# A change to a kernel

A Trainium2 kernel in raw Bass. Each change is traced through the code before it is run; then its result is given, and at the end why.

## The inputs

From the reference program:

~~~python
kernel_name = 'mk_seq_postln_d1_jaxref_r4_6ea101'
~~~

The reference program's inputs, by name, type and shape:

~~~text
L0_attn_u: float32 [1, 4096, 512]
L0_attn_W_in: float32 [512, 2320]
L0_attn_conv_w: float32 [4, 1280]
L0_attn_conv_b: float32 [1280]
L0_attn_dt_bias: float32 [16]
L0_attn_A_log: float32 [16]
L0_attn_D: float32 [16]
L0_attn_norm_scale: float32 [1024]
L0_attn_W_out: float32 [1024, 512]
L0_ffn_W_up: float32 [2048, 512]
L0_ffn_b_up: float32 [2048]
L0_ffn_W_down: float32 [256, 2048]
L0_ffn_b_down: float32 [256]
L0_ffn_W_q: float32 [1024, 256]
L0_ffn_keys: float32 [8, 64, 2, 64]
L0_ffn_down_embed: float32 [4096, 256]
L0_ffn_up_embed: float32 [4096, 512]
~~~

## The kernel

This version passes the check below. Parts that the changes do not touch are left out, as marked.

~~~python
from contextlib import ExitStack
import numpy as np
import concourse.bass as bass
from concourse import mybir
F32 = mybir.dt.float32
U32 = mybir.dt.uint32
ALU = mybir.AluOpType
ACT = mybir.ActivationFunctionType
AX = mybir.AxisListType
P = 128
T = 4096
D = 512
DI = 1024
NS = 128
NH = 16
HD = 64
TAPS = 4
CONV = DI + 2 * NS
DPROJ = 2 * DI + 2 * NS + NH
DC = 2048
DP = 256
EH = 8
TOP = 8
NK = 64
HALF = 64
NE = NK * NK
ROW = DP + D
NT = T // P
KD = D // P
KC = CONV // P
KX = DI // P
PARTS = 3
KU = DC // P
DMA_SCRATCH = 8192
KP = DP // P
RING = 13
PICKS = EH * TOP
NG = 2 * EH
DTB = 8
EPS = 1e-5
BANK = 512
BUFS = 4
GROUPS = ("DD", "PPPD", "DD", "DDD", "PPD", "DDD", "PD", "DDD", "PDDD", "DDD", "DDD", "PDDD", "PDD", "PPPD", "PP", "PD", "PPPPD", "D", "PDD", "PPPPD", "D", "DD")
NEW = 4
LAG = 2
NGRP = len(GROUPS)
FIRST = [sum(len(x) for x in GROUPS[:g]) for g in range(NGRP + 1)]
KINDS = "".join(GROUPS)
PE_ROWS = [k for k in range(PICKS) if KINDS[k] == "P"]
DVE_ROWS = [k for k in range(PICKS) if KINDS[k] == "D"]
NPR = len(PE_ROWS)
assert FIRST[NGRP] == PICKS and FIRST[NEW] < RING
def rows_of(g, kind):
    return [k for k in range(FIRST[g], FIRST[g + 1]) if KINDS[k] == kind]
def build(nc, uT, u, W_in, W_out, W_upT, W_downT, W_q, keysT, embed, consts, iota8, conv_w, conv_b,
          dt_bias, A_log, D_cols, norm_cols, b_up, b_down, out):
    with ExitStack() as ctx:
        def sb(name, shape, dt=F32):
            return ctx.enter_context(nc.sbuf_tensor(name, shape, dt))
        def sem(name):
            return ctx.enter_context(nc.semaphore(name))
# ... lines 62 to 67 left out
        ident, later, upto, ones = (cst[:, n, :] for n in range(4))
# ... lines 69 to 75 left out
        small = sb("small", [P, 3, NH])
        steps = sb("steps", [P, NT, NH])
# ... lines 78 to 82 left out
        h1 = sb("h1", [P, 2, BANK])
        xc = sb("xc", [P, KC, P])
        zs = sb("zs", [P, DI])
        cur = sb("cur", [P, 2, NH])
        decay = sb("decay", [P, 3, NH])
        seg = sb("seg", [P, NH, P])
        bcb = sb("bcb", [P, 2, P])
        xdt = sb("xdt", [P, DI])
        xdec = sb("xdec", [P, DI])
        state = sb("state", [P, DI])
        x1 = sb("x1", [P, D])
        st6 = sb("st6", [P, 6])
        mv = sb("mv", [P, 2])
        sm = sb("sm", [P, 8])
# ... lines 97 to 107 left out
        raised = sb("raised", [P, EH, TOP])
        coef = sb("coef", [P, PICKS])
        scaled = sb("scaled", [P, BUFS, D])
        turned = sb("turned", [P, D])
        st6b = sb("st6b", [P, 6])
        mvb = sb("mvb", [P, 2])
        smb = sb("smb", [P, 2])
        uT_v = ut[:, :].rearrange("p (k c) -> p k c", k=KD)
        prob_v = prob[:, :, :].rearrange("p n k -> p (n k)")
        ixy = v1[:, :, :].rearrange("p (b n) k -> p b (n k)", b=2)
# ... lines 118 to 122 left out
        u_tok = zs[:, D:DI]
        x1T = zs[:, 0:D].rearrange("p (k c) -> p k c", k=KD)
        hT = zs[:, D + DP:DI].rearrange("p (k c) -> p k c", k=KP)
        allsc = xdt[:, 0:BANK].rearrange("p (n c) -> p n c", n=EH)
        hot = xdt[:, :].rearrange("p (g k a) -> p g k a", g=NG, a=TOP)
        x1_new = xdt[:, 0:D]
        total, obuf = acc[:, 0, :], acc[:, 1, :]
        bank = [ctx.enter_context(nc.psum_tensor(f"bank{n}", [P, BANK], F32)) for n in range(8)]
        Z_BANKS, SEG_BANKS, XT_BANKS, MISC, YOFF_BANKS = (0, 2), (4, 1, 0, 2), (4, 1), 0, (2, 0)
        Y_BANKS, ST_BANKS, YT_BANKS, OP, XBC_BANKS = (6, 7), (4, 1), (2, 0), 6, (7, 2, 0)
        X1T, UP_BANKS, DOWN, HT, SIM_BANKS, SUM, BACK = 6, (4, 1, 7, 2), 6, 6, (7, 6), 5, 2
        running = bank[3]
        XR_BANKS = (4, 1, 4)
        stage = ring[:, :, :].rearrange("p a b -> p (a b)")
        WQ_END = NG * DP + NG * NK
# ... lines 138 to 150 left out
        out_done = sem("out_done")
# ... lines 152 to 160 left out
            sem(n) for n in ("hist_ok", "raw_ok", "tap_ok", "xc_ok", "z_ok", "am_ok", "e_ok", "dec_ok"))
        xr_mm, xr_ok, skip_ok = sem("xr_mm"), sem("xr_ok"), sem("skip_ok")
        h1_copied, h1_turned = sem("h1_copied"), sem("h1_turned")
        yT_ok, sq_ok, rms_ok, ln_ok, x1T_ok, h1_ok, hT_ok, exp_ok, hcur_ok, coef_ok, scaled_ok, turned_ok, ln2_ok, saved_ok = (
            sem(n) for n in ("yT_ok", "sq_ok", "rms_ok", "ln_ok", "x1T_ok", "h1_ok", "hT_ok", "exp_ok", "hcur_ok",
                             "coef_ok", "scaled_ok", "turned_ok", "ln2_ok", "saved_ok"))
        cur_ok, conv_ok, cbm_ok, xdt_ok, g_ok, xdec_ok, yoff_ok, y_half, y_ok, dcy_ok, st_ok, rr_ok, bn_ok, x1_ok, h_ok = (
            sem(n) for n in ("cur_ok", "conv_ok", "cbm_ok", "xdt_ok", "g_ok", "xdec_ok", "yoff_ok", "y_half", "y_ok",
                             "dcy_ok", "st_ok", "rr_ok", "bn_ok", "x1_ok", "h_ok"))
        top1_ok, found_ok, pair_ok, top2_ok, pick_ok, ixy_ok, idx_ok, soft_ok, dot_ok, row_used, sum_ok, r2_ok, o_ok = (
            sem(n) for n in ("top1_ok", "found_ok", "pair_ok", "top2_ok", "pick_ok", "ixy_ok", "idx_ok", "soft_ok", "dot_ok",
# ... lines 172 to 174 left out
        def _(sp):
            def load_u_block(b):
                sp.dma_start(u_stage[b % 2], uT[b * DTB:(b + 1) * DTB].rearrange("t p (k c) -> p t k c", k=KD))\
                    .then_inc(ublk_in[b % 2], 16)
            sp.dma_start(wq_stage, W_q.rearrange("(g n) c -> n g c", n=HALF)).then_inc(wq_in, 16)
            sp.dma_start(key_stage, keysT).then_inc(wq_in, 16)
            load_u_block(0)
            sp.dma_start(ut[:, :], uT[0]).then_inc(ut_in, 16)
            sp.wait_ge(keyw_mm, 4)
            sp.wait_ge(dt_mm, 2)
            load_u_block(1)
            for b in range(2, NT // DTB):
                sp.wait_ge(dt_mm, 2 * b - 2)
                load_u_block(b)
            sp.wait_ge(y_ok, 2)
            sp.dma_start(u_tok, u[0]).then_inc(utok_in, 16)
            def load_ut(i):
                sp.wait_ge(z_mm, 2 * i)
                sp.dma_start(ut[:, :], uT[bass.ds(i, 1)].rearrange("t p c -> p (t c)")).then_inc(ut_in, 16)
            def load_u(i):
                sp.wait_ge(y_ok, 2 * i + 2)
                sp.dma_start(u_tok, u[bass.ds(i, 1)].rearrange("t p c -> p (t c)")).then_inc(utok_in, 16)
            def store(t):
                sp.wait_ge(o_ok, t + 1)
                sp.dma_start(out[bass.ds(t, 1)].rearrange("t p c -> p (t c)"), obuf).then_inc(out_done, 16)
            load_ut(1)
            load_u(1)
            load_ut(2)
            for i in range(2, NT - 1):
                load_u(i)
                load_ut(i + 1)
                store(i - 2)
            load_u(NT - 1)
            store(NT - 3)
            store(NT - 2)
            store(NT - 1)
            sp.wait_ge(out_done, 16 * NT + 16)
        @block.gpsimd
        def _(pool):
            pool.memset(epsc[:, :], EPS).then_inc(zeroed, 1)
            pool.memset(smb[:, :], 0.0).then_inc(out_done, 16)
            pool.memset(state[:, :], 0.0).then_inc(zeroed, 1)
            pool.memset(raw[:, :, 0:TAPS - 1], 0.0).then_inc(zeroed, 1)
            def gathers(t, half, first):
                pool.wait_ge(idx_ok, t + 1)
                for k in range(PICKS):
                    j, of = (k - RING, t) if k >= RING else (max(range(k, PICKS, RING)), t - 1)
                    if k >= RING or not first:
                        if j in PE_ROWS:
                            pool.wait_ge(scaled_ok, NPR * of + PE_ROWS.index(j) + 1)
                        else:
                            pool.wait_ge(row_used, len(DVE_ROWS) * of + DVE_ROWS.index(j) + 1)
                    pool.indirect_dma_start(
                        out=ring[:, k % RING, :], out_offset=None, in_=embed,
                        in_offset=bass.IndirectOffsetOnAxis(ap=idx[:, half, k:k + 1], axis=0))\
                        .then_inc(row_in[k % RING], 16)
            gathers(0, 0, True)
            for j in range(0, (NT - 2) // 2):
                gathers(2 * j + 1, 1, False)
                gathers(2 * j + 2, 0, False)
            gathers(NT - 1, 1, False)
        @block.tensor
        def _(pe):
# ... lines 238 to 257 left out
            def turn_dt(b):
                pe.wait_ge(dt_copied, 2 * b + 2)
                for j in range(DTB):
                    at = dt_stage[j // (DTB // 2)]
                    col = j % (DTB // 2) * P
                    m = pe.transpose(bank[dt_banks[0]][:, j * NH:(j + 1) * NH], at[0:NH, col:col + P],
                                     ident[0:NH, 0:NH])
                m.then_inc(dt_turned, 1)
# ... lines 266 to 294 left out
            def z_proj(i, b):
                if b == 0:
                    pe.wait_ge(tap_ok, PARTS * (i + 1))
                for k in range(KD):
                    m = pe.matmul(bank[Z_BANKS[b]][:, :], uT_v[:, k, :], w_in[:, k, b * BANK:(b + 1) * BANK],
                                  start=(k == 0), stop=(k == KD - 1))
                m.then_inc(z_mm, 1)
            def step_sums(i, b):
                if b >= 2:
                    pe.wait_ge(z_ok, 2 * i + b - 1)
                pe.wait_ge(am_ok, 4 * i + b + 1)
                pe.matmul(bank[SEG_BANKS[b]][:, :], later, seg[:, 4 * b:4 * b + 4, :],
                          start=True, stop=True).then_inc(seg_mm, 1)
            def turn_x(i):
# ... lines 309 to 315 left out
                pe.wait_ge(e_ok, 4 * i + 3)
                pe.transpose(bank[MISC][:, 0:P], xc[:, KX, :], ident)
                pe.matmul(bank[MISC][:, P:2 * P], xc[:, KX, :], xc[:, KX + 1, :], start=True, stop=True)
                pe.matmul(bank[MISC][:, 2 * P:2 * P + NH], upto, cur[:, 1, :], start=True, stop=True)
                pe.matmul(bank[MISC][:, 2 * P + NH:2 * P + 2 * NH], later, cur[:, 1, :], start=True, stop=True)
                pe.matmul(bank[MISC][:, 3 * P:3 * P + NH], ones, cur[:, 1, :], start=True, stop=True)\
                    .then_inc(cb_mm, 1)
            def y_off(i, first):
                if first:
                    pe.wait_ge(zeroed, 3)
                else:
                    pe.wait_ge(st_ok, 2 * i)
                pe.wait_ge(e_ok, 4 * i + 4)
                for b in range(2):
                    if b == 1:
                        pe.wait_ge(dec_ok, 4 * i + 4)
                    m = pe.matmul(bank[YOFF_BANKS[b]][:, :], xc[:, KX + 1, :], state[:, b * BANK:(b + 1) * BANK],
                                  start=True, stop=True)
                m.then_inc(yoff_mm, 1)
# ... lines 335 to 352 left out
            def state_in(i):
                pe.wait_ge(dec_ok, 4 * i + 4)
                for b in range(2):
                    pe.wait_ge(xdec_ok, 2 * i + b + 1)
                    pe.matmul(bank[ST_BANKS[b]][:, :], btok, xdec[:, b * BANK:(b + 1) * BANK],
                              start=True, stop=True).then_inc(st_mm, 1)
            def turn_y(i):
                pe.wait_ge(y_ok, 2 * i + 2)
                for c in range(KX):
                    m = pe.transpose(bank[YT_BANKS[c // 4]][:, (c % 4) * P:(c % 4 + 1) * P], y[:, c * P:(c + 1) * P],
                                     ident)
                    if c % 4 == 3:
                        m.then_inc(yT_mm, 1)
            def out_proj(i, first, b):
                if first and b == 0:
                    pe.wait_ge(const_made, KX)
                pe.wait_ge(yT_ok, 2 * i + b + 1)
                for c in range(4 * b, 4 * b + 4):
                    m = pe.matmul(bank[OP][:, :], yT[:, c * P:(c + 1) * P], w_out[:, c, :],
                                  start=(c == 0), stop=(c == KX - 1))
                if b == 1:
                    m.then_inc(op_mm, 1)
            def turn_x1(i):
                pe.wait_ge(x1_ok, i + 1)
                for k in range(KD):
                    m = pe.transpose(bank[X1T][:, k * P:(k + 1) * P], x1_new[:, k * P:(k + 1) * P], ident)
                m.then_inc(x1T_mm, 1)
            def up_proj(i, b, first, ahead):
                if b == 0:
                    if first:
                        pe.wait_ge(w_up_in, 16)
                    pe.wait_ge(x1T_ok, i + 1)
                if b < 2:
                    pe.wait_ge(st_ok, 2 * i + b + 1)
                elif ahead:
                    pe.wait_ge(tap_ok, PARTS * (i + 1) + b - 1)
                for k in range(KD):
                    m = pe.matmul(bank[UP_BANKS[b]][:, :], x1T[:, k, :], w_up[:, k, b * BANK:(b + 1) * BANK],
                                  start=(k == 0), stop=(k == KD - 1))
                m.then_inc(h1_mm, 1)
            def turn_up(i, b):
                pe.wait_ge(h1_copied, 4 * i + b + 1)
                for c in range(4):
                    m = pe.transpose(bank[UP_BANKS[b]][:, c * P:(c + 1) * P], h1[:, b % 2, c * P:(c + 1) * P], ident)
                m.then_inc(h1_turned, 1)
# ... lines 398 to 407 left out
            def turn_h(i, ahead):
                pe.wait_ge(h_ok, i + 1)
                for c in range(KP):
                    m = pe.transpose(bank[HT][:, c * P:(c + 1) * P], h[:, c * P:(c + 1) * P], ident)
                m.then_inc(hT_mm, 1)
            def key_scores(i, b):
                if b == 0:
                    pe.wait_ge(hT_ok, i + 1)
                for c in range(KP):
                    m = pe.matmul(bank[SIM_BANKS[b]][:, :], hT[:, c, :], w_key[:, c, b * BANK:(b + 1) * BANK],
                                  start=(c == 0), stop=(c == KP - 1))
                m.then_inc(sim_mm, 1)
# ... lines 420 to 430 left out
            def turn_back(t):
                pe.wait_ge(turned_ok, t + 1)
                for c in range(KD):
                    m = pe.transpose(bank[BACK][:, c * P:(c + 1) * P], turned[:, c * P:(c + 1) * P], ident)
                m.then_inc(back_mm, 1)
            def tile(i, first, ahead):
                def old(*which):
                    for g in which:
                        if not first:
                            weighted(i - 1, g, False)
                def new(*which):
                    for g in which:
                        weighted(i, g, first)
# ... lines 444 to 534 left out
        def _(act):
# ... lines 536 to 549 left out
            def copy_dt(b):
                for half in range(2):
                    act.wait_ge(dt_mm, 2 * b + half + 1)
                    act.activation(dt_stage[half][0:NH, :], bank[dt_banks[half]][0:NH, :], ACT.Copy).then_inc(dt_copied, 1)
            def soft_parts(n):
                act.wait_ge(dt_raw, 1 if n == 0 else NT // DTB)
                act.activation(soft_buf[n][0].rearrange("p (t c) -> p t c", c=NH), steps[:, soft_tiles[n], :], ACT.Abs)\
                    .then_inc(dt_act, 1)
                act.wait_ge(dt_act, 2 * n + 1)
                act.activation(soft_buf[n][0], soft_buf[n][0], ACT.Exp, scale=-1.0).then_inc(dt_act, 1)
# ... lines 560 to 565 left out
            def coefs(t, g):
                if g == 0:
                    act.wait_ge(soft_ok, 4 * t + 4)
                act.wait_ge(dot_ok, NGRP * t + g + 1)
                for k in range(FIRST[g], FIRST[g + 1]):
                    m = act.activation(coef[:, k:k + 1], prob_v[:, k:k + 1], ACT.Silu, scale=zp[:, k:k + 1])
                m.then_inc(coef_ok, 1)
                mine = rows_of(g, "P")
                if mine:
                    act.wait_ge(coef_ok, NGRP * t + g + 1)
                for k in mine:
                    n = NPR * t + PE_ROWS.index(k)
                    if n >= BUFS:
                        act.wait_ge(row_pe, n - BUFS + 1)
                    act.activation(scaled[:, n % BUFS, :], ring[:, k % RING, DP:ROW], ACT.Copy, scale=coef[:, k:k + 1])\
                        .then_inc(scaled_ok, 1)
            def sum_out(t):
                act.wait_ge(row_pe, NPR * (t + 1))
                if t > 0:
                    act.wait_ge(back_mm, t)
                act.activation(turned[:, :], bank[SUM][:, :], ACT.Copy).then_inc(turned_ok, 1)
            def xbc_copy(i, part):
                if part == 0 and i > 0:
                    act.wait_ge(y_mm, i)
                act.wait_ge(xr_mm, 3 * i + part + 1)
                n = min(4, KC - 4 * part)
                act.activation(seg[:, 4 * part:4 * part + n, :],
                               bank[XR_BANKS[part]][:, 0:n * P].rearrange("p (a c) -> p a c", a=n), ACT.Copy)\
                    .then_inc(xr_ok, 1)
# ... lines 595 to 607 left out
            def conv_silu(i):
                act.wait_ge(conv_ok, PARTS * 3 * (i + 1))
                act.activation(xc[:, :, :], xc[:, :, :], ACT.Silu).then_inc(xc_ok, 1)
                act.activation(raw[:, :, 0:TAPS - 1], raw[:, :, P:P + TAPS - 1], ACT.Copy).then_inc(hist_ok, 1)
            def skip_term(i):
                act.wait_ge(xc_ok, i + 1)
                act.wait_ge(hist_ok, i + 1)
                for c in range(KX):
                    m = act.activation(xskip[:, c, :], xc[:, c, :], ACT.Copy, scale=dcol[:, c:c + 1])
                m.then_inc(skip_ok, 1)
            def masked_steps(i, which, first):
                act.wait_ge(cur_ok, 2 * i + 2)
                if not first:
                    act.wait_ge(hp_mm, i)
                for hh in which:
                    m = act.activation(seg[:, hh, :], upto, ACT.Copy, scale=cur[:, 1, hh:hh + 1])
                    if hh % 4 == 3:
                        m.then_inc(am_ok, 1)
            def gate(i, first, b):
                act.wait_ge(z_mm, 2 * i + b + 1)
                if b == 0 and not first:
                    act.wait_ge(sim_mm, 2 * i)
                act.activation(zs[:, b * BANK:(b + 1) * BANK], bank[Z_BANKS[b]][:, :], ACT.Silu).then_inc(z_ok, 1)
            def decays(i, first):
# ... lines 632 to 635 left out
                act.wait_ge(cb_mm, i + 1)
                act.activation(decay[:, 0, :], bank[MISC][:, 2 * P:2 * P + NH], ACT.Exp).then_inc(dec_ok, 1)
                act.activation(decay[:, 1, :], bank[MISC][:, 3 * P:3 * P + NH], ACT.Exp).then_inc(dec_ok, 1)
                act.activation(decay[:, 2, :], bank[MISC][:, 2 * P + NH:2 * P + 2 * NH], ACT.Exp).then_inc(dec_ok, 1)
# ... lines 640 to 644 left out
            def end_decay(i, which):
                act.wait_ge(xdt_ok, 2 * i + 2)
                act.wait_ge(dec_ok, 4 * i + 3)
                for hh in which:
                    m = act.activation(xdec[:, hh * HD:(hh + 1) * HD], xdt[:, hh * HD:(hh + 1) * HD], ACT.Copy,
                                       scale=decay[:, 2, hh:hh + 1])
                m.then_inc(xdec_ok, 1)
            def state_decay(i, which):
                act.wait_ge(yoff_mm, i + 1)
                act.wait_ge(dec_ok, 4 * i + 2)
                for hh in which:
                    m = act.activation(state[:, hh * HD:(hh + 1) * HD], state[:, hh * HD:(hh + 1) * HD], ACT.Copy,
                                       scale=decay[:, 1, hh:hh + 1])
                m.then_inc(dcy_ok, 1)
            def turn_y(i):
                for b in range(2):
                    act.wait_ge(yT_mm, 2 * i + b + 1)
                    if b == 0:
                        act.wait_ge(st_mm, 2 * i + 2)
                    act.activation(yT[:, b * BANK:(b + 1) * BANK], bank[YT_BANKS[b]][:, :], ACT.Identity).then_inc(yT_ok, 1)
            def gated_squares(i):
                act.wait_ge(yT_mm, 2 * i + 2)
                act.activation(y[:, :], y[:, :], ACT.Square, accum_out=sm[:, 0:1]).then_inc(sq_ok, 1)
            def gated_rms(i):
                act.wait_ge(sq_ok, i + 1)
                act.activation(sm[:, 1:2], sm[:, 0:1], ACT.Sqrt, scale=1.0 / DI, bias=epsc[:, :]).then_inc(rms_ok, 1)
            def deviation(i):
                act.wait_ge(bn_ok, 4 * i + 3)
                act.activation(sm[:, 3:4], mv[:, 1:2], ACT.Sqrt, bias=epsc[:, :]).then_inc(ln_ok, 1)
            def turn_x1(i):
                act.wait_ge(x1T_mm, i + 1)
                act.activation(x1T, bank[X1T][:, :].rearrange("p (a c) -> p a c", a=KD), ACT.Copy).then_inc(x1T_ok, 1)
            def up_copy(i, b):
                act.wait_ge(h1_mm, 4 * i + b + 1)
                if 4 * i + b >= 2:
                    act.wait_ge(h1_turned, 4 * i + b - 1)
                act.activation(h1[:, b % 2, :], bank[UP_BANKS[b]][:, :], ACT.Copy).then_inc(h1_copied, 1)
            def up_silu(i, b):
                act.wait_ge(h1_turned, 4 * i + b + 1)
                for c in range(4 * b, 4 * b + 4):
                    m = act.activation(h1T[:, c, :], bank[UP_BANKS[b]][:, (c % 4) * P:(c % 4 + 1) * P], ACT.Silu,
                                       bias=bup[:, c:c + 1])
                m.then_inc(h1_ok, 1)
            def turn_h(i):
                act.wait_ge(hT_mm, i + 1)
                act.activation(hT, bank[HT][:, 0:DP].rearrange("p (a c) -> p a c", a=KP), ACT.Copy).then_inc(hT_ok, 1)
            def soft_exp(i):
                act.wait_ge(soft_ok, 4 * i + 1)
                act.activation(raised[:, :, :], raised[:, :, :], ACT.Exp).then_inc(exp_ok, 1)
            def back_sqrt(t):
                act.wait_ge(sum_ok, 3 * t + 3)
                act.activation(smb[:, 0:1], mvb[:, 1:2], ACT.Sqrt, bias=epsc[:, :]).then_inc(ln2_ok, 1)
            def hand_over(i, first):
                act.wait_ge(h_ok, i + 1)
                if not first:
                    act.wait_ge(dot_ok, NGRP * i)
                act.activation(hcur[:, :], h[:, :], ACT.Copy).then_inc(hcur_ok, 1)
            def save_x1(i, first):
                act.wait_ge(x1_ok, i + 1)
                if not first:
                    act.wait_ge(row_used, len(DVE_ROWS) * i - len(DVE_ROWS) + 1)
                act.activation(x1[:, :], x1_new, ACT.Copy).then_inc(saved_ok, 1)
            def tile(i, first, ahead):
                def old(*which):
                    for g in which:
                        if not first:
                            coefs(i - 1, g)
                def new(*which):
                    for g in which:
                        coefs(i, g)
# ... lines 715 to 726 left out
                up_copy(i, 0)
                old(8)
                up_silu(i, 0)
                save_x1(i, first)
                up_copy(i, 1)
                up_silu(i, 1)
                up_copy(i, 2)
# ... lines 734 to 782 left out
                new(3)
                if ahead:
                    deviation(i + 1)
            for b in range(3):
                xbc_copy(0, b)
            for b in range(3):
                inputs(0, b)
# ... lines 790 to 805 left out
            deviation(0)
            copy_dt(3)
            soft_parts(1)
            tile(0, True, True)
            for i in range(1, NT - 1):
                tile(i, False, True)
            tile(NT - 1, False, False)
            for g in range(NEW, NGRP):
                coefs(NT - 1, g)
            sum_out(NT - 1)
            back_sqrt(NT - 1)
        @block.vector
        def _(dve):
            for c in range(2 * KP):
                dve.wait_ge(keyw_mm, c + 1)
# ... lines 821 to 823 left out
            def raw_dt(b):
                dve.wait_ge(dt_turned, b + 1)
                dve.tensor_tensor(steps[:, b * DTB:(b + 1) * DTB, :],
                                  bank[dt_banks[0]][:, 0:DTB * NH].rearrange("p (t n) -> p t n", n=NH),
                                  small[:, 0:1, :].to_broadcast([P, DTB, NH]), ALU.add).then_inc(dt_raw, 1)
            def softplus(n):
                e, p, r = soft_buf[n]
                x = steps[:, soft_tiles[n], :].rearrange("p a b -> p (a b)")
                at = 16 * n
                dve.wait_ge(dt_act, 2 * n + 2)
                dve.tensor_scalar(r, e, 2.0, None, ALU.add).then_inc(dt_dve, 1)
                dve.wait_ge(dt_dve, at + 1)
                dve.reciprocal(r, r).then_inc(dt_dve, 1)
                dve.wait_ge(dt_dve, at + 2)
                dve.tensor_tensor(r, e, r, ALU.mult).then_inc(dt_dve, 1)
                dve.wait_ge(dt_dve, at + 3)
                dve.tensor_tensor(e, r, r, ALU.mult).then_inc(dt_dve, 1)
                dve.wait_ge(dt_dve, at + 4)
                dve.tensor_scalar(p, e, 1.0 / 17, None, ALU.mult).then_inc(dt_dve, 1)
                for m, odd in enumerate((15, 13, 11, 9, 7, 5, 3)):
                    dve.wait_ge(dt_dve, at + 5 + m)
                    dve.scalar_tensor_tensor(out=p, in0=p, scalar=1.0 / odd, in1=e, op0=ALU.add, op1=ALU.mult)\
                        .then_inc(dt_dve, 1)
                dve.wait_ge(dt_dve, at + 12)
                dve.scalar_tensor_tensor(out=p, in0=p, scalar=1.0, in1=r, op0=ALU.add, op1=ALU.mult)\
                    .then_inc(dt_dve, 1)
                dve.tensor_scalar(x, x, 0.0, 0.5, ALU.max, ALU.mult).then_inc(dt_dve, 1)
                dve.wait_ge(dt_dve, at + 14)
                dve.tensor_tensor(p, p, x, ALU.add).then_inc(dt_dve, 1)
                dve.wait_ge(dt_dve, at + 15)
                dve.tensor_scalar(x, p, 2.0, None, ALU.mult).then_inc(dt_dve, 1)
                dve.wait_ge(dt_dve, at + 16)
            raw_dt(0)
            softplus(0)
            dve.wait_ge(expa_made, 1)
            dve.wait_ge(zeroed, 3)
            def heads(ap):
                return ap.rearrange("p (n c) -> p n c", c=HD)
            def time_steps(i):
                dt_i = steps[:, bass.ds(i, 1), :]
                dve.tensor_scalar(cur[:, 0:1, :], dt_i, 1.0, None, ALU.mult).then_inc(cur_ok, 1)
                dve.scalar_tensor_tensor(out=cur[:, 1:2, :], in0=dt_i, scalar=-1.0, in1=small[:, 2:3, :],
                                         op0=ALU.mult, op1=ALU.mult).then_inc(cur_ok, 1)
            def convolve(i, j, part):
                if j == 0:
                    dve.wait_ge(tap_ok, PARTS * i + part + 1)
                else:
                    dve.wait_ge(conv_ok, PARTS * (3 * i + j - 1) + part + 1)
                for c in range(4 * part, min(4 * part + 4, KC)):
                    m = dve.scalar_tensor_tensor(out=xc[:, c, :], in0=raw[:, c, j:j + P], scalar=taps[:, c, j:j + 1],
                                                 in1=xc[:, c, :], op0=ALU.mult, op1=ALU.add)
                m.then_inc(conv_ok, 1)
            def scaled_x(i):
                for b in range(2):
                    dve.wait_ge(xT_mm, 2 * i + b + 1)
                    dve.tensor_tensor(heads(xdt[:, b * BANK:(b + 1) * BANK]), heads(bank[XT_BANKS[b]][:, :]),
                                      cur[:, 0, 8 * b:8 * b + 8].unsqueeze(2).to_broadcast([P, 8, HD]),
                                      ALU.mult).then_inc(xdt_ok, 1)
            def masked_products(i):
                dve.wait_ge(dec_ok, 4 * i + 4)
                dve.tensor_tensor(cbm, cbm, upto, ALU.mult).then_inc(cbm_ok, 1)
                dve.wait_ge(e_ok, 4 * i + 4)
                dve.wait_ge(cbm_ok, i + 1)
                dve.tensor_tensor(seg[:, :, :], seg[:, :, :], cbm.unsqueeze(1).to_broadcast([P, NH, P]),
                                  ALU.mult).then_inc(g_ok, 1)
            def scan_out(i, b):
                dve.wait_ge(yoff_mm, i + 1)
                dve.wait_ge(xdec_ok, 2 * i + 2)
                dve.wait_ge(y_mm, i + 1)
                half = slice(b * BANK, (b + 1) * BANK)
                dve.tensor_tensor(heads(y[:, half]), heads(bank[YOFF_BANKS[b]][:, :]),
                                  decay[:, 0, 8 * b:8 * b + 8].unsqueeze(2).to_broadcast([P, 8, HD]),
                                  ALU.mult).then_inc(yoff_ok, 1)
            def scan_add(i, b):
                half = slice(b * BANK, (b + 1) * BANK)
                dve.wait_ge(yoff_ok, 2 * i + b + 1)
                dve.tensor_tensor(y[:, half], y[:, half], bank[Y_BANKS[b]][:, :], ALU.add).then_inc(y_half, 1)
            def scan_gate(i, b):
                half = slice(b * BANK, (b + 1) * BANK)
                dve.wait_ge(z_ok, 2 * i + 2)
                dve.wait_ge(y_half, 2 * i + b + 1)
                dve.tensor_tensor(y[:, half], y[:, half], zs[:, half], ALU.mult).then_inc(y_ok, 1)
            def new_state(i):
                dve.wait_ge(dcy_ok, 2 * i + 2)
                for b in range(2):
                    dve.wait_ge(st_mm, 2 * i + b + 1)
                    dve.tensor_tensor(state[:, b * BANK:(b + 1) * BANK], state[:, b * BANK:(b + 1) * BANK],
                                      bank[ST_BANKS[b]][:, :], ALU.add).then_inc(st_ok, 1)
            def residual(i):
                dve.wait_ge(rms_ok, i + 1)
                dve.reciprocal(sm[:, 2:3], sm[:, 1:2]).then_inc(rr_ok, 1)
                dve.wait_ge(rr_ok, i + 1)
                dve.wait_ge(op_mm, i + 1)
                dve.wait_ge(utok_in, 16 * i + 16)
                dve.scalar_tensor_tensor(out=x1_new, in0=bank[OP][:, :], scalar=sm[:, 2:3], in1=u_tok,
                                         op0=ALU.mult, op1=ALU.add).then_inc(bn_ok, 1)
                dve.wait_ge(bn_ok, 4 * i + 1)
                dve.bn_stats(st6[:, :], x1_new).then_inc(bn_ok, 1)
                dve.wait_ge(bn_ok, 4 * i + 2)
                dve.bn_aggr(mv[:, :], st6[:, :]).then_inc(bn_ok, 1)
            def norm1(i):
                dve.wait_ge(ln_ok, i + 1)
                dve.reciprocal(sm[:, 4:5], sm[:, 3:4]).then_inc(bn_ok, 1)
                dve.wait_ge(bn_ok, 4 * i + 4)
                dve.tensor_scalar(x1_new, x1_new, mv[:, 0:1], sm[:, 4:5], ALU.subtract, ALU.mult).then_inc(x1_ok, 1)
            def private(i, first):
                dve.wait_ge(hp_mm, i + 1)
                if not first:
                    dve.wait_ge(hcur_ok, i)
                dve.tensor_tensor(h[:, :], bank[DOWN][:, 0:DP], bdown[:, :], ALU.add).then_inc(h_ok, 1)
            def top_half(i, b):
                dve.wait_ge(sim_mm, 2 * i + b + 1)
                for g in range(8 * b, 8 * b + 8):
                    m = dve.max(out=v1[:, g, :], in_=bank[SIM_BANKS[b]][:, (g % 8) * NK:(g % 8 + 1) * NK])
                m.then_inc(top1_ok, 1)
            def find_half(i, b):
                dve.wait_ge(top1_ok, 2 * i + b + 1)
                for g in range(8 * b, 8 * b + 8):
                    m = dve.max_index(i1[:, g, :], v1[:, g, :], bank[SIM_BANKS[b]][:, (g % 8) * NK:(g % 8 + 1) * NK])
                m.then_inc(found_ok, 1)
            def pair_sums(i):
                dve.wait_ge(top1_ok, 2 * i + 2)
                dve.wait_ge(saved_ok, i + 1)
                dve.tensor_tensor(allsc.rearrange("p n (a b) -> p n a b", a=TOP),
                                  v1[:, 0:EH, :].unsqueeze(3).to_broadcast([P, EH, TOP, TOP]),
                                  v1[:, EH:NG, :].unsqueeze(2).to_broadcast([P, EH, TOP, TOP]), ALU.add).then_inc(pair_ok, 1)
            def top_pairs(i):
                dve.wait_ge(pair_ok, i + 1)
                for n in range(EH):
                    m = dve.max(out=v2[:, n, :], in_=allsc[:, n, :])
                m.then_inc(top2_ok, 1)
            def shifted(i):
                dve.wait_ge(top2_ok, 4 * i + 1)
                dve.tensor_tensor(raised[:, :, :], v2[:, :, :], v2[:, :, 0:1].to_broadcast([P, EH, TOP]), ALU.subtract)\
                    .then_inc(soft_ok, 1)
            def find_pairs(i):
                dve.wait_ge(top2_ok, 4 * i + 1)
                for n in range(EH):
                    m = dve.max_index(pk[:, n, :], v2[:, n, :], allsc[:, n, :])
                m.then_inc(top2_ok, 1)
            def places(i):
                dve.wait_ge(top2_ok, 4 * i + 2)
                dve.tensor_scalar(place[:, 1, :, :], pk[:, :, :], TOP - 1, None, ALU.bitwise_and).then_inc(top2_ok, 1)
                dve.wait_ge(top2_ok, 4 * i + 3)
                dve.tensor_scalar(pk[:, :, :], pk[:, :, :], 3, None, ALU.logical_shift_right).then_inc(top2_ok, 1)
            def picked(i):
                dve.wait_ge(found_ok, 2 * i + 2)
                dve.wait_ge(top2_ok, 4 * i + 4)
                for n in range(TOP):
                    dve.scalar_tensor_tensor(out=hot[:, :, :, n], in0=place[:, :, :, :].rearrange("p b n k -> p (b n) k"),
                                             scalar=float(n), in1=i1[:, :, n:n + 1].to_broadcast([P, NG, TOP]),
                                             op0=ALU.is_equal, op1=ALU.mult).then_inc(pick_ok, 1)
            def numbers(i):
                dve.wait_ge(pick_ok, TOP * (i + 1))
                dve.tensor_reduce(ixy[:, :, :], hot.rearrange("p (b n) k a -> p b (n k) a", b=2), AX.X, ALU.add).then_inc(ixy_ok, 1)
                dve.wait_ge(ixy_ok, i + 1)
                dve.scalar_tensor_tensor(out=idx[:, bass.ds(i % 2, 1), :], in0=ixy[:, 0:1, :], scalar=float(NK), in1=ixy[:, 1:2, :],
                                         op0=ALU.mult, op1=ALU.add).then_inc(idx_ok, 1)
            def softmax(i, first):
# ... lines 983 to 989 left out
                dve.tensor_tensor(prob[:, :, :], raised[:, :, :], psm[:, 1, :].unsqueeze(2).to_broadcast([P, EH, TOP]),
                                  ALU.mult).then_inc(soft_ok, 1)
            def uses(k):
                return len(range(k % RING, PICKS, RING))
            def dot(t, k, last):
                dve.wait_ge(row_in[k % RING], 16 * (uses(k) * t + k // RING + 1))
                m = dve.scalar_tensor_tensor(out=ring[:, k % RING, 0:DP], in0=ring[:, k % RING, 0:DP], scalar=1.0,
                                             in1=hcur[:, :], op0=ALU.mult, op1=ALU.mult, accum_out=zp[:, k:k + 1])
                if last:
                    m.then_inc(dot_ok, 1)
            def weigh(t, k, first):
                n = DVE_ROWS.index(k)
                if n == 0:
                    dve.wait_ge(saved_ok, t + 1)
                if n > 0 or not first:
                    dve.wait_ge(row_used, len(DVE_ROWS) * t + n)
                if n == len(DVE_ROWS) - 1 and not first:
                    dve.wait_ge(o_ok, t)
                dve.scalar_tensor_tensor(out=total if n == len(DVE_ROWS) - 1 else running[:, :],
                                         in0=ring[:, k % RING, DP:ROW], scalar=coef[:, k:k + 1],
                                         in1=x1[:, :] if n == 0 else running[:, :],
                                         op0=ALU.mult, op1=ALU.add).then_inc(row_used, 1)
            def weigh_all(t, g, first):
                for n in range(g - LAG + 1, g + 1):
                    mine = rows_of(n, "D")
                    if mine:
                        dve.wait_ge(coef_ok, NGRP * t + n + 1)
                    for k in mine:
                        weigh(t, k, first)
            def group(t, g, first):
# ... lines 1020 to 1024 left out
                for n in range(max(len(mine), len(late))):
                    if n < len(mine):
                        dot(t, mine[n], n == len(mine) - 1)
                    if n < len(late):
                        if n == 0:
                            dve.wait_ge(coef_ok, NGRP * t + g - LAG + 1)
                        weigh(t, late[n], first)
            def back_sum(t):
                dve.wait_ge(row_used, len(DVE_ROWS) * (t + 1))
                dve.wait_ge(back_mm, t + 1)
                dve.tensor_tensor(total, total, bank[BACK][:, :], ALU.add).then_inc(sum_ok, 1)
                dve.wait_ge(sum_ok, 3 * t + 1)
                dve.bn_stats(st6b[:, :], total).then_inc(sum_ok, 1)
                dve.wait_ge(sum_ok, 3 * t + 2)
                dve.bn_aggr(mvb[:, :], st6b[:, :]).then_inc(sum_ok, 1)
            def back_norm(t):
                dve.wait_ge(ln2_ok, t + 1)
                dve.reciprocal(smb[:, 1:2], smb[:, 0:1]).then_inc(r2_ok, 1)
                dve.wait_ge(r2_ok, t + 1)
                dve.wait_ge(out_done, 16 * t + 16)
                dve.tensor_scalar(obuf, total, mvb[:, 0:1], smb[:, 1:2], ALU.subtract, ALU.mult)\
                    .then_inc(o_ok, 1)
            def tile(i, first, ahead):
                def old(*which):
                    for g in which:
                        if not first:
                            group(i - 1, g, False)
                def new(*which):
                    for g in which:
                        group(i, g, first)
# ... lines 1055 to 1058 left out
                if ahead:
                    convolve(i + 1, 0, 1)
                    convolve(i + 1, 0, 2)
                    time_steps(i + 1)
                old(8)
                if ahead:
                    convolve(i + 1, 1, 0)
# ... lines 1066 to 1117 left out
                    back_norm(i - 1)
                if ahead:
                    norm1(i + 1)
            time_steps(0)
            for j in range(TAPS - 1):
                for part in range(PARTS):
                    convolve(0, j, part)
# ... lines 1125 to 1137 left out
            norm1(0)
            raw_dt(3)
            softplus(1)
            tile(0, True, True)
            for i in range(1, NT - 1):
                tile(i, False, True)
            tile(NT - 1, False, False)
# ... lines 1145 to 1149 left out
def kernel(L0_attn_u, L0_attn_W_in, L0_attn_conv_w, L0_attn_conv_b, L0_attn_dt_bias, L0_attn_A_log, L0_attn_D,
# ... lines 1151 to 1154 left out
    def a(x):
        return np.asarray(x)
    def c(x):
        return np.ascontiguousarray(x)
    def rows(x):
        return c(np.broadcast_to(a(x)[None, :], (P, x.shape[0])))
    def cols(x, n):
        return c(a(x).reshape(n, P).T)
# ... lines 1163 to 1188 left out
    args = [nc.dram_tensor(n, x.shape, mybir.dt.from_np(x.dtype), kind="ExternalInput").ap() for n, x in arrays.items()]
    args.append(nc.dram_tensor("out", (NT, P, D), F32, kind="ExternalOutput").ap())
# ... lines 1191 to 1194 left out
~~~

## The check

Each version is built for the chip and then run in the instruction-level simulator with its race detector on. The run must end, and the outputs must be finite and agree with the reference within bounds. A version can fail by a data race, a semaphore race, a deadlock, NaN or inf, wrong values, a read of memory that it has not written, or a refusal by the build. The simulator fills memory that was never written with NaN and refuses most reads of bytes that still belong to an earlier tile.

## Change 1, to the kernel above

~~~diff
--- before.py
+++ after.py
@@ -83,7 +83,7 @@
         h1 = sb("h1", [P, 2, BANK])
         xc = sb("xc", [P, KC, P])
         zs = sb("zs", [P, DI])
-        cur = sb("cur", [P, 2, NH])
+        decs = sb("decs", [P, NT, NH])
         decay = sb("decay", [P, 3, NH])
         seg = sb("seg", [P, NH, P])
         bcb = sb("bcb", [P, 2, P])
@@ -108,10 +108,9 @@
         raised = sb("raised", [P, EH, TOP])
         coef = sb("coef", [P, PICKS])
         scaled = sb("scaled", [P, BUFS, D])
-        turned = sb("turned", [P, D])
         st6b = sb("st6b", [P, 6])
         mvb = sb("mvb", [P, 2])
-        smb = sb("smb", [P, 2])
+        smb = sb("smb", [P, 3])
         uT_v = ut[:, :].rearrange("p (k c) -> p k c", k=KD)
         prob_v = prob[:, :, :].rearrange("p n k -> p (n k)")
         ixy = v1[:, :, :].rearrange("p (b n) k -> p b (n k)", b=2)
@@ -125,7 +124,8 @@
         hT = zs[:, D + DP:DI].rearrange("p (k c) -> p k c", k=KP)
         allsc = xdt[:, 0:BANK].rearrange("p (n c) -> p n c", n=EH)
         hot = xdt[:, :].rearrange("p (g k a) -> p g k a", g=NG, a=TOP)
-        x1_new = xdt[:, 0:D]
+        turned = h1[:, 0, :]
+        x1_raw = xdt[:, 0:D]
         total, obuf = acc[:, 0, :], acc[:, 1, :]
         bank = [ctx.enter_context(nc.psum_tensor(f"bank{n}", [P, BANK], F32)) for n in range(8)]
         Z_BANKS, SEG_BANKS, XT_BANKS, MISC, YOFF_BANKS = (0, 2), (4, 1, 0, 2), (4, 1), 0, (2, 0)
@@ -161,11 +161,11 @@
             sem(n) for n in ("hist_ok", "raw_ok", "tap_ok", "xc_ok", "z_ok", "am_ok", "e_ok", "dec_ok"))
         xr_mm, xr_ok, skip_ok = sem("xr_mm"), sem("xr_ok"), sem("skip_ok")
         h1_copied, h1_turned = sem("h1_copied"), sem("h1_turned")
-        yT_ok, sq_ok, rms_ok, ln_ok, x1T_ok, h1_ok, hT_ok, exp_ok, hcur_ok, coef_ok, scaled_ok, turned_ok, ln2_ok, saved_ok = (
+        yT_ok, sq_ok, rms_ok, ln_ok, x1T_ok, h1_ok, hT_ok, exp_ok, hcur_ok, coef_ok, scaled_ok, turned_ok, ln2_ok = (
             sem(n) for n in ("yT_ok", "sq_ok", "rms_ok", "ln_ok", "x1T_ok", "h1_ok", "hT_ok", "exp_ok", "hcur_ok",
-                             "coef_ok", "scaled_ok", "turned_ok", "ln2_ok", "saved_ok"))
-        cur_ok, conv_ok, cbm_ok, xdt_ok, g_ok, xdec_ok, yoff_ok, y_half, y_ok, dcy_ok, st_ok, rr_ok, bn_ok, x1_ok, h_ok = (
-            sem(n) for n in ("cur_ok", "conv_ok", "cbm_ok", "xdt_ok", "g_ok", "xdec_ok", "yoff_ok", "y_half", "y_ok",
+                             "coef_ok", "scaled_ok", "turned_ok", "ln2_ok"))
+        decs_ok, conv_ok, cbm_ok, xdt_ok, g_ok, xdec_ok, yoff_ok, y_half, y_ok, dcy_ok, st_ok, rr_ok, bn_ok, x1_ok, h_ok = (
+            sem(n) for n in ("decs_ok", "conv_ok", "cbm_ok", "xdt_ok", "g_ok", "xdec_ok", "yoff_ok", "y_half", "y_ok",
                              "dcy_ok", "st_ok", "rr_ok", "bn_ok", "x1_ok", "h_ok"))
         top1_ok, found_ok, pair_ok, top2_ok, pick_ok, ixy_ok, idx_ok, soft_ok, dot_ok, row_used, sum_ok, r2_ok, o_ok = (
             sem(n) for n in ("top1_ok", "found_ok", "pair_ok", "top2_ok", "pick_ok", "ixy_ok", "idx_ok", "soft_ok", "dot_ok",
@@ -316,9 +316,9 @@
                 pe.wait_ge(e_ok, 4 * i + 3)
                 pe.transpose(bank[MISC][:, 0:P], xc[:, KX, :], ident)
                 pe.matmul(bank[MISC][:, P:2 * P], xc[:, KX, :], xc[:, KX + 1, :], start=True, stop=True)
-                pe.matmul(bank[MISC][:, 2 * P:2 * P + NH], upto, cur[:, 1, :], start=True, stop=True)
-                pe.matmul(bank[MISC][:, 2 * P + NH:2 * P + 2 * NH], later, cur[:, 1, :], start=True, stop=True)
-                pe.matmul(bank[MISC][:, 3 * P:3 * P + NH], ones, cur[:, 1, :], start=True, stop=True)\
+                pe.matmul(bank[MISC][:, 2 * P:2 * P + NH], upto, decs[:, i, :], start=True, stop=True)
+                pe.matmul(bank[MISC][:, 2 * P + NH:2 * P + 2 * NH], later, decs[:, i, :], start=True, stop=True)
+                pe.matmul(bank[MISC][:, 3 * P:3 * P + NH], ones, decs[:, i, :], start=True, stop=True)\
                     .then_inc(cb_mm, 1)
             def y_off(i, first):
                 if first:
@@ -375,7 +375,7 @@
             def turn_x1(i):
                 pe.wait_ge(x1_ok, i + 1)
                 for k in range(KD):
-                    m = pe.transpose(bank[X1T][:, k * P:(k + 1) * P], x1_new[:, k * P:(k + 1) * P], ident)
+                    m = pe.transpose(bank[X1T][:, k * P:(k + 1) * P], x1[:, k * P:(k + 1) * P], ident)
                 m.then_inc(x1T_mm, 1)
             def up_proj(i, b, first, ahead):
                 if b == 0:
@@ -583,7 +583,7 @@
                 act.wait_ge(row_pe, NPR * (t + 1))
                 if t > 0:
                     act.wait_ge(back_mm, t)
-                act.activation(turned[:, :], bank[SUM][:, :], ACT.Copy).then_inc(turned_ok, 1)
+                act.activation(turned, bank[SUM][:, :], ACT.Copy).then_inc(turned_ok, 1)
             def xbc_copy(i, part):
                 if part == 0 and i > 0:
                     act.wait_ge(y_mm, i)
@@ -616,11 +616,11 @@
                     m = act.activation(xskip[:, c, :], xc[:, c, :], ACT.Copy, scale=dcol[:, c:c + 1])
                 m.then_inc(skip_ok, 1)
             def masked_steps(i, which, first):
-                act.wait_ge(cur_ok, 2 * i + 2)
+                act.wait_ge(decs_ok, 1 if i < DTB else 2)
                 if not first:
                     act.wait_ge(hp_mm, i)
                 for hh in which:
-                    m = act.activation(seg[:, hh, :], upto, ACT.Copy, scale=cur[:, 1, hh:hh + 1])
+                    m = act.activation(seg[:, hh, :], upto, ACT.Copy, scale=decs[:, i, hh:hh + 1])
                     if hh % 4 == 3:
                         m.then_inc(am_ok, 1)
             def gate(i, first, b):
@@ -669,7 +669,7 @@
                 act.wait_ge(sq_ok, i + 1)
                 act.activation(sm[:, 1:2], sm[:, 0:1], ACT.Sqrt, scale=1.0 / DI, bias=epsc[:, :]).then_inc(rms_ok, 1)
             def deviation(i):
-                act.wait_ge(bn_ok, 4 * i + 3)
+                act.wait_ge(bn_ok, 5 * i + 3)
                 act.activation(sm[:, 3:4], mv[:, 1:2], ACT.Sqrt, bias=epsc[:, :]).then_inc(ln_ok, 1)
             def turn_x1(i):
                 act.wait_ge(x1T_mm, i + 1)
@@ -699,11 +699,15 @@
                 if not first:
                     act.wait_ge(dot_ok, NGRP * i)
                 act.activation(hcur[:, :], h[:, :], ACT.Copy).then_inc(hcur_ok, 1)
-            def save_x1(i, first):
-                act.wait_ge(x1_ok, i + 1)
-                if not first:
-                    act.wait_ge(row_used, len(DVE_ROWS) * i - len(DVE_ROWS) + 1)
-                act.activation(x1[:, :], x1_new, ACT.Copy).then_inc(saved_ok, 1)
+            def x1_norm(i):
+                act.wait_ge(bn_ok, 5 * i + 5)
+                if i > 0:
+                    act.wait_ge(row_used, len(DVE_ROWS) * (i - 1) + 1)
+                act.activation(x1[:, :], x1_raw, ACT.Identity, bias=sm[:, 5:6], scale=sm[:, 4:5]).then_inc(x1_ok, 1)
+            def out_norm(t):
+                act.wait_ge(r2_ok, 2 * t + 2)
+                act.wait_ge(out_done, 16 * t + 16)
+                act.activation(obuf, total, ACT.Identity, bias=smb[:, 2:3], scale=smb[:, 1:2]).then_inc(o_ok, 1)
             def tile(i, first, ahead):
                 def old(*which):
                     for g in which:
@@ -727,7 +731,8 @@
                 up_copy(i, 0)
                 old(8)
                 up_silu(i, 0)
-                save_x1(i, first)
+                if i >= 2:
+                    out_norm(i - 2)
                 up_copy(i, 1)
                 up_silu(i, 1)
                 up_copy(i, 2)
@@ -783,6 +788,7 @@
                 new(3)
                 if ahead:
                     deviation(i + 1)
+                    x1_norm(i + 1)
             for b in range(3):
                 xbc_copy(0, b)
             for b in range(3):
@@ -806,14 +812,17 @@
             deviation(0)
             copy_dt(3)
             soft_parts(1)
+            x1_norm(0)
             tile(0, True, True)
             for i in range(1, NT - 1):
                 tile(i, False, True)
             tile(NT - 1, False, False)
+            out_norm(NT - 2)
             for g in range(NEW, NGRP):
                 coefs(NT - 1, g)
             sum_out(NT - 1)
             back_sqrt(NT - 1)
+            out_norm(NT - 1)
         @block.vector
         def _(dve):
             for c in range(2 * KP):
@@ -853,17 +862,19 @@
                 dve.wait_ge(dt_dve, at + 15)
                 dve.tensor_scalar(x, p, 2.0, None, ALU.mult).then_inc(dt_dve, 1)
                 dve.wait_ge(dt_dve, at + 16)
+            def step_decays(n):
+                tiles = slice(0, DTB) if n == 0 else slice(DTB, NT)
+                count = DTB if n == 0 else NT - DTB
+                dve.scalar_tensor_tensor(out=decs[:, tiles, :], in0=steps[:, tiles, :], scalar=-1.0,
+                                         in1=small[:, 2:3, :].to_broadcast([P, count, NH]),
+                                         op0=ALU.mult, op1=ALU.mult).then_inc(decs_ok, 1)
             raw_dt(0)
             softplus(0)
             dve.wait_ge(expa_made, 1)
+            step_decays(0)
             dve.wait_ge(zeroed, 3)
             def heads(ap):
                 return ap.rearrange("p (n c) -> p n c", c=HD)
-            def time_steps(i):
-                dt_i = steps[:, bass.ds(i, 1), :]
-                dve.tensor_scalar(cur[:, 0:1, :], dt_i, 1.0, None, ALU.mult).then_inc(cur_ok, 1)
-                dve.scalar_tensor_tensor(out=cur[:, 1:2, :], in0=dt_i, scalar=-1.0, in1=small[:, 2:3, :],
-                                         op0=ALU.mult, op1=ALU.mult).then_inc(cur_ok, 1)
             def convolve(i, j, part):
                 if j == 0:
                     dve.wait_ge(tap_ok, PARTS * i + part + 1)
@@ -877,7 +888,7 @@
                 for b in range(2):
                     dve.wait_ge(xT_mm, 2 * i + b + 1)
                     dve.tensor_tensor(heads(xdt[:, b * BANK:(b + 1) * BANK]), heads(bank[XT_BANKS[b]][:, :]),
-                                      cur[:, 0, 8 * b:8 * b + 8].unsqueeze(2).to_broadcast([P, 8, HD]),
+                                      steps[:, i, 8 * b:8 * b + 8].unsqueeze(2).to_broadcast([P, 8, HD]),
                                       ALU.mult).then_inc(xdt_ok, 1)
             def masked_products(i):
                 dve.wait_ge(dec_ok, 4 * i + 4)
@@ -915,17 +926,18 @@
                 dve.wait_ge(rr_ok, i + 1)
                 dve.wait_ge(op_mm, i + 1)
                 dve.wait_ge(utok_in, 16 * i + 16)
-                dve.scalar_tensor_tensor(out=x1_new, in0=bank[OP][:, :], scalar=sm[:, 2:3], in1=u_tok,
+                dve.scalar_tensor_tensor(out=x1_raw, in0=bank[OP][:, :], scalar=sm[:, 2:3], in1=u_tok,
                                          op0=ALU.mult, op1=ALU.add).then_inc(bn_ok, 1)
-                dve.wait_ge(bn_ok, 4 * i + 1)
-                dve.bn_stats(st6[:, :], x1_new).then_inc(bn_ok, 1)
-                dve.wait_ge(bn_ok, 4 * i + 2)
+                dve.wait_ge(bn_ok, 5 * i + 1)
+                dve.bn_stats(st6[:, :], x1_raw).then_inc(bn_ok, 1)
+                dve.wait_ge(bn_ok, 5 * i + 2)
                 dve.bn_aggr(mv[:, :], st6[:, :]).then_inc(bn_ok, 1)
             def norm1(i):
                 dve.wait_ge(ln_ok, i + 1)
                 dve.reciprocal(sm[:, 4:5], sm[:, 3:4]).then_inc(bn_ok, 1)
-                dve.wait_ge(bn_ok, 4 * i + 4)
-                dve.tensor_scalar(x1_new, x1_new, mv[:, 0:1], sm[:, 4:5], ALU.subtract, ALU.mult).then_inc(x1_ok, 1)
+                dve.wait_ge(bn_ok, 5 * i + 4)
+                dve.scalar_tensor_tensor(out=sm[:, 5:6], in0=mv[:, 0:1], scalar=-1.0, in1=sm[:, 4:5], op0=ALU.mult, op1=ALU.mult)\
+                    .then_inc(bn_ok, 1)
             def private(i, first):
                 dve.wait_ge(hp_mm, i + 1)
                 if not first:
@@ -943,7 +955,7 @@
                 m.then_inc(found_ok, 1)
             def pair_sums(i):
                 dve.wait_ge(top1_ok, 2 * i + 2)
-                dve.wait_ge(saved_ok, i + 1)
+                dve.wait_ge(x1_ok, i + 1)
                 dve.tensor_tensor(allsc.rearrange("p n (a b) -> p n a b", a=TOP),
                                   v1[:, 0:EH, :].unsqueeze(3).to_broadcast([P, EH, TOP, TOP]),
                                   v1[:, EH:NG, :].unsqueeze(2).to_broadcast([P, EH, TOP, TOP]), ALU.add).then_inc(pair_ok, 1)
@@ -1000,7 +1012,7 @@
             def weigh(t, k, first):
                 n = DVE_ROWS.index(k)
                 if n == 0:
-                    dve.wait_ge(saved_ok, t + 1)
+                    dve.wait_ge(x1_ok, t + 1)
                 if n > 0 or not first:
                     dve.wait_ge(row_used, len(DVE_ROWS) * t + n)
                 if n == len(DVE_ROWS) - 1 and not first:
@@ -1040,10 +1052,9 @@
             def back_norm(t):
                 dve.wait_ge(ln2_ok, t + 1)
                 dve.reciprocal(smb[:, 1:2], smb[:, 0:1]).then_inc(r2_ok, 1)
-                dve.wait_ge(r2_ok, t + 1)
-                dve.wait_ge(out_done, 16 * t + 16)
-                dve.tensor_scalar(obuf, total, mvb[:, 0:1], smb[:, 1:2], ALU.subtract, ALU.mult)\
-                    .then_inc(o_ok, 1)
+                dve.wait_ge(r2_ok, 2 * t + 1)
+                dve.scalar_tensor_tensor(out=smb[:, 2:3], in0=mvb[:, 0:1], scalar=-1.0, in1=smb[:, 1:2], op0=ALU.mult, op1=ALU.mult)\
+                    .then_inc(r2_ok, 1)
             def tile(i, first, ahead):
                 def old(*which):
                     for g in which:
@@ -1059,7 +1070,6 @@
                 if ahead:
                     convolve(i + 1, 0, 1)
                     convolve(i + 1, 0, 2)
-                    time_steps(i + 1)
                 old(8)
                 if ahead:
                     convolve(i + 1, 1, 0)
@@ -1118,7 +1128,6 @@
                     back_norm(i - 1)
                 if ahead:
                     norm1(i + 1)
-            time_steps(0)
             for j in range(TAPS - 1):
                 for part in range(PARTS):
                     convolve(0, j, part)
@@ -1138,6 +1147,7 @@
             norm1(0)
             raw_dt(3)
             softplus(1)
+            step_decays(1)
             tile(0, True, True)
             for i in range(1, NT - 1):
                 tile(i, False, True)
~~~

### Trace

1. Hunks in order.
- `cur` leaves; `decs` [P, 32, 16] arrives.
- The `turned` tensor leaves; `smb` grows from 2 to 3 columns.
- `turned = h1[:, 0, :]`; `x1_new` becomes `x1_raw`, the same bytes of `xdt`.
- `saved_ok` goes; `cur_ok` becomes `decs_ok`.
- PE `turn_x` reads `decs[:, i, :]`; PE `turn_x1` reads `x1`.
- ACT `sum_out` writes the alias; `masked_steps` waits on `decs_ok` and scales by `decs`.
- `bn_ok` goes from 4 to 5 per tile (`deviation`, `residual`, `norm1`).
- `save_x1` is replaced by `x1_norm` (ACT, writes `x1`, increments `x1_ok`); `out_norm` (ACT, writes `obuf`, increments `o_ok`) is new. Call sites are in the tile, prologue and tail.
- DVE: `step_decays` replaces `time_steps`; `scaled_x` reads `steps`.
- `norm1` and `back_norm` now end in a negative-mean-times-reciprocal column. `pair_sums` and `weigh` wait `x1_ok`; `r2_ok` is 2 per tile.

2. Space. `decs` takes 32*16*4 = 2048 B. `turned` gives back 2048 B and `cur` 128 B, and `smb` adds 4 B. The total does not grow.

3. Are `decs` written before they are read? `softplus(0)` ends with `dve.wait_ge(dt_dve, at + 16)`, so its last write to `steps` has landed. Then come `dve.wait_ge(expa_made, 1)` and `step_decays(0)`, giving tiles 0..7 and `decs_ok` = 1. `step_decays(1)` follows `softplus(1)`, giving tiles 8..31 and `decs_ok` = 2. The reader uses `1 if i < DTB else 2`: i = 0, 7 wait for 1 and i = 8, 31 wait for 2. Here `i` is a Python integer from `range`. The increments come from one engine in order, so each threshold names one producer. The broadcast of `small[:, 2:3, :]` has the form used in `raw_dt`.

4. PE has no wait on `decs_ok`. Does `turn_x` see the data? It waits `e_ok, 4 * i + 3`. The PE also ran `step_sums` behind `pe.wait_ge(am_ok, 4 * i + b + 1)`, and `am_ok` comes from `masked_steps`, which waited `decs_ok`. The chain is closed by the `am_ok` wait. The old two-slot `cur` was rewritten per tile; `decs` is never rewritten, so no write-after-read remains. `scaled_x` reads `steps[:, i, ...]` on the engine that wrote it, after the `at + 16` wait. The definition of `soft_tiles` is left out.

5. `bn_ok` values. Tile 0: residual reaches 1, 2, 3, and norm1 reaches 4, 5. `deviation` waits 3, `norm1` waits 4 before reading `sm[:, 4:5]`, and `x1_norm` waits 5. Tile 1: 6, 7, 8, 9, 10 against 5*1+1, +2, +3, +4, +5. Tile 31: 156..160. All fit. The arithmetic scale*x + (-mean*scale) is the layer norm, up to rounding. ACTIVATE takes [P,1] scale and bias and computes func(scale*in + bias), as the Trainium skill's ScalarE page states, so the operands are legal.

6. Can `sm[:, 4:6]` be rewritten under `x1_norm(i)`? `norm1(i+1)` waits `ln_ok, i + 2`, which comes from `deviation(i+1)`. That sits on ACT after `x1_norm(i)`, and ScalarE is strict FIFO per the Trainium skill's PSUM page. The rewrite therefore follows the read.

7. Can `x1` be overwritten too early? `x1_norm(i+1)` runs at the end of ACT tile i, a whole stage earlier than `save_x1` did. Its readers are `weigh(i, 0)` and PE `turn_x1(i)`. It waits `row_used, len(DVE_ROWS) * i + 1`, which is exactly `weigh(i, 0)` completed. For i+1 = 1 that is count 1; for 31 it is 30*len+1. The PE read is covered by ACT's own `act.wait_ge(x1T_mm, i + 1)` in `turn_x1(i)`, needed before `up_copy(i, 0)` can have data.

8. Does that wait hang? ACT has just issued `new(3)`, whose `coefs(i, 3)` waits `dot_ok` of group 3. DVE runs group 2 before group 3. With LAG 2, group 2 carries the weigh of group 0, and `GROUPS[0]` is "DD", so k = 0 is weighed there. Its `coef_ok` need is `coefs(i, 0)`, earlier on ACT. The row is consumed without anything behind `x1_norm`. `norm1(i+1)` needs `deviation(i+1)`, the ACT instruction just in front. No cycle forms in the printed lines.

9. Reuse of `xdt`. `x1_raw` is read by ACT in `x1_norm(i)`; `allsc` overwrites it in `pair_sums(i)`, which now waits `x1_ok, i + 1`. `hot` comes later on DVE. PE no longer reads that region as x1. In the prologue `x1_norm(0)` follows `soft_parts(1)`, which waits on `raw_dt(3)`; DVE issues that after `norm1(0)`, so progress is possible. What backs `soft_buf[1]` is left out, so whether it overlaps `x1` cannot be judged.

10. `turned` over `h1[:, 0, :]`. `up_copy(i, 0)` and `up_copy(i, 2)` write this slot, and PE `turn_up` reads it. Before `sum_out(i-1)`, ACT must have passed `up_silu(i, 2)`, whose `h1_turned, 4 * i + 3` covers the last reader. `sum_out` needs `row_pe` for all P rows, up to group 20, while the ups begin at `old(8)`; its exact place is left out. In the other direction, can `up_copy(i+1, 0)` overwrite `turned` before `turn_back(i-1)` read it? DVE `back_sum(i-1)` waits `back_mm, i`, and ACT `back_sqrt(i-1)` waits `sum_ok, 3 * t + 3` after it. The printed end of DVE tile i holds `back_norm(i-1)`, which needs that sqrt. The next tile's x1 comes from the `norm1(i+1)` behind it, so `h1_mm` for tile i+1 follows the read.

11. `out_norm`. Tile 2 runs t = 0: `r2_ok` 2, `out_done` 16 (the memset). Tile 31 runs t = 29; then come t = 30 and, after the sqrt, t = 31 with `r2_ok` 64. All 32 tiles are produced once. `back_norm(t)` gives 2t+1 and 2t+2, and the inner wait 2t+1 protects `smb[:, 1:2]`.

12. `total` and `smb` now outlive `back_norm(t)` until ACT tile t+2. The writer of `total` for t+1 is the last `weigh`, with `dve.wait_ge(o_ok, t)` in its own numbering: tile t+1 waits `o_ok` = t+1, so `out_norm(t)` is complete. `back_norm(t+1)` follows that row and also `back_sum`, so `smb[:, 1:3]` is safe as well. Is this a cycle? The last row of tile i-1 is weighed in DVE tile i and needs `out_norm(i-2)`, placed just after `up_silu(i, 0)`, near group 8. In the drain, `out_norm(NT - 2)` precedes the remaining `coefs`.

13. SP order. `store(i-2)` waits `o_ok` = i-1, now met early in tile i rather than at the end of tile i-1. Behind it stand `load_u(i+1)`, needed by `residual(i+1)` late in tile i, and `load_ut(i+2)`. In front, `load_ut(i+1)` is already issued. Nothing before `out_norm(i-2)` needs a load behind that store. `obuf` is protected by `out_done, 16 * t + 16`, reached only when store t-1 has fully landed, with one store in flight.

14. Weighing up. No printed line gives a fault. The riskiest new access is the early overwrite of `x1` by `x1_norm(i+1)`, closed by `act.wait_ge(row_used, len(DVE_ROWS) * (i - 1) + 1)`. Next is the `h1` alias, closed by the `h1_turned` and `back_mm` chains, with some placement unseen. The remaining doubt is unseen scratch aliasing in the prologue. The forecast is a pass.

Verdict before the run: it passes the check (chance of passing: 82 in 100).

### Result

The version passed the check.

## Why change 1 passed

A near version deadlocked:

~~~text
DeadlockException: Deadlock detected!
simulate(): machine quiescent with 40 timeline(s) still parked — deadlock:
  core 0 I-19436: parked on SemWait { wait: SyncWait { sync_type: semaphore, id: 206, ant_name: Some("r2_ok"), wait_mode: sem_ge_imm, wait_value: Some(2), wait_reg: None }, receive_overhead_ns: 4 }
  core 0 I-30159: parked on SemWait { wait: SyncWait { sync_type: semaphore, id: 176, ant_name: Some("coef_ok"), wait_mode: sem_ge_imm, wait_value: Some(10), wait_reg: None }, receive_overhead_ns: 11 }
[cut]
~~~

From that version to this one:

~~~diff
--- before.py
+++ after.py
@@ -732,6 +732,6 @@
                 old(8)
                 up_silu(i, 0)
-                if not first:
-                    out_norm(i - 1)
+                if i >= 2:
+                    out_norm(i - 2)
                 up_copy(i, 1)
                 up_silu(i, 1)
@@ -818,4 +818,5 @@
                 tile(i, False, True)
             tile(NT - 1, False, False)
+            out_norm(NT - 2)
             for g in range(NEW, NGRP):
                 coefs(NT - 1, g)
~~~

The easiest place to break was the position of `out_norm` in ACT's in-order stream. After `old(8)` in tile i, ACT calls `out_norm(i - 2)`, which waits `r2_ok` for 2(i-2)+2 = 2i-2. `back_norm(i - 2)` supplies that at the end of DVE's tile i-1, so ACT need not finish anything more.

The near version called `out_norm(i - 1)` there. In tile 1 that is `out_norm(0)`, waiting `r2_ok` 2. The second increment comes from `back_norm(0)`, near the end of DVE tile 1. The message shows I-19436 parked on `r2_ok` 2 and I-30159 on `coef_ok` 10. The latter is likely DVE's wait NGRP*0+9+1, for `coefs(0, 9)`, which ACT issues only after the parked `out_norm(0)`. Each engine waits for work behind the other's stopped instruction. The rule comes from the code's program order and the message.

The shift also meets the consumer's need: the last `weigh` of tile i-1 waits `o_ok` i-1, which `out_norm(i - 2)` brings. `out_norm(NT - 2)` before the remaining `coefs` does the same for the last tile.

On a chip. No chip run of this version is shown, and a pass in the simulator leaves that open.

The trace in hindsight. The forecast was right. Steps 11 and 12 decided it: the counts of `r2_ok` and `o_ok` and the place of `out_norm`, though step 12 asks "Is this a cycle?" and never writes out the `r2_ok` side.

Step 10, "all P rows, up to group 20", is false: `GROUPS[20]` is "D", and the last P row is in group 19.

Step 6, "The rewrite therefore follows the read", rests on ACT queue order together with the waited `ln_ok`, whose increment is on an ACT instruction behind `x1_norm(i)`. Another line that covers it is `dve.wait_ge(x1_ok, i + 1)` in `pair_sums(i)`, likely ahead of `norm1(i + 1)` on DVE.

Steps 4, 8, 10 and 12 rest partly on unseen tile or group order. The pass settles the open `soft_buf` doubt of step 9 for the simulator only.

To carry over. When a normalisation moves from one in-order engine to another, check at its new place that the semaphore it waits on can be reached without anything queued behind it, and that its own increment comes before the consumer that needs it, the drain after the last tile included.
